# A change to a kernel

A Trainium2 kernel in raw Bass. Each change is traced through the code before it is run; then its result is given, and at the end why.

## The inputs

The reference program's inputs, by name, type and shape:

~~~text
L0_attn_x: float32 [8, 256, 128]
L0_attn_Wq: float32 [128, 128]
L0_attn_bq: float32 [128]
L0_attn_Wkd: float32 [128, 64]
L0_attn_bkd: float32 [64]
L0_attn_Wku: float32 [32, 256]
L0_attn_bku: float32 [256]
L0_attn_Wo: float32 [128, 128]
L0_attn_bo: float32 [128]
L0_ffn_shared_w1: float32 [512, 128]
L0_ffn_shared_b1: float32 [512]
L0_ffn_shared_w2: float32 [128, 512]
L0_ffn_shared_b2: float32 [128]
L0_ffn_router_w: float32 [8, 128]
L0_ffn_router_b: float32 [8]
L0_ffn_spec_w1: float32 [8, 512, 128]
L0_ffn_spec_b1: float32 [8, 512]
L0_ffn_spec_w2: float32 [8, 128, 512]
L0_ffn_spec_b2: float32 [8, 128]
L0_c: float32 [8, 128]
L0_wmod: float32 [128, 768]
L1_attn_alpha: float32 [1, 1, 128]
L1_attn_fc_w: float32 [128, 128]
L1_attn_fc_b: float32 [128]
L1_attn_fc_r_w: float32 [128, 128]
L1_attn_fc_r_b: float32 [128]
L1_attn_fc_i_w: float32 [128, 128]
L1_attn_fc_i_b: float32 [128]
L1_attn_fc_gate_w: float32 [128, 128]
L1_attn_fc_gate_b: float32 [128]
L1_attn_norm_w: float32 [128]
L1_attn_norm2_w: float32 [128]
L1_attn_mlp_gate_w: float32 [384, 128]
L1_attn_mlp_gate_b: float32 [384]
L1_attn_mlp_fc_w: float32 [384, 128]
L1_attn_mlp_fc_b: float32 [384]
L1_attn_out_w: float32 [128, 384]
L1_attn_out_b: float32 [128]
L1_ffn_Wg: float32 [128, 8]
L1_ffn_W1: float32 [8, 128, 256]
L1_ffn_W3: float32 [8, 128, 256]
L1_ffn_W2: float32 [8, 256, 128]
L1_c: float32 [8, 128]
L1_wmod: float32 [128, 768]
~~~

## The kernel

This version passes the check below. Parts that the changes do not touch are left out, as marked.

~~~python
import concourse.bass as bass
from concourse import mybir
from contextlib import ExitStack
TOK, D, BATCHES, SEQ = 2048, 128, 8, 256
BLK, NBLK = 512, 4
HEADS, HD, GROUPS = 16, 8, 4
UNITS = BATCHES * GROUPS
E0, F0 = 9, 512
E1, F1 = 8, 256
SCALE = HD ** -0.5
MASKED = -1e30
VECS = dict(bo=1, bq=4, bk=4, q_sign=1, q_keep=1, k_sign=1, k_keep=1, b1=4 * E0, pb=4, gb=3, fb=3,
# ... lines 13 to 22 left out
def build(nc, xT, wmod, vecs, mats, kmats, rows, b2, w0, w1, comb0, comb1, outT):
# ... lines 24 to 26 left out
    with ctx:
# ... lines 28 to 31 left out
        def f(ap):
            return ap.bitcast(f32)
        def blk(tile, t, n=BLK):
            return tile[:, t * n:(t + 1) * n]
        X = sb("X", [128, TOK])
        HN = sb("HN", [128, TOK])
        HH = sb("HH", [128, TOK], r32)
        HL = sb("HL", [128, TOK], r32)
        XC = sb("XC", [128, TOK])
        STAT = sb("STAT", [128, TOK])
        AR = sb("AR", [128, 17408])
        RA = sb("RA", [128, 8192], r32)
        WS = sb("WS", [128, 1024])
        WH = sb("WH", [128, 2, 1024], r32)
        WL = sb("WL", [128, 2, 1024], r32)
        V = sb("V", [128, VN])
        M = sb("M", [128, MN])
        LH = sb("LH", [128, MATS["l1"]], r32)
        LL = sb("LL", [128, MATS["l1"]], r32)
        KM = sb("KM", [64, 640])
        ROWS = sb("ROWS", [128, 136])
        B2 = sb("B2", [E0, 128])
        MOD = sb("MOD", [128, 2, 6, 8])
        MC = sb("MC", [128, 2, 2, 8])
        GS = sb("GS", [128, 2, 2, 8])
        GA = sb("GA", [128, 2, 2, 8])
        MG = sb("MG", [128, 2, 2, 8])
        BI = sb("BI", [128, 2, 4])
        SC = sb("SC", [128, 16])
        CON = sb("CON", [128, 4])
        OND = sb("OND", [128, 128])
        IDF = sb("IDF", [128, 128])
        IDB = sb("IDB", [128, 128], bf16)
        MKQ = sb("MKQ", [128, 128], bf16)
        MKK = sb("MKK", [128, 128], bf16)
        SP = sb("SP", [128, 4])
        PS = ctx.enter_context(nc.psum_tensor("PS", [128, 8, 512], f32))
        def vec(name, i=0):
            return V[:, VAT[name] + i:VAT[name] + i + 1]
        def mat(name, i=0, n=128):
            return M[:, MAT_AT[name] + i * n:MAT_AT[name] + (i + 1) * n]
# ... lines 73 to 77 left out
        VX = (HH, HL)
# ... lines 79 to 89 left out
        MP = sb("MP", [128, 2, 128])
        OT = sb("OT", [128, 2, 256])
        SU = sb("SU", [128, 2, 256])
        G = AR[:, 0:2048].rearrange("p (c n) -> p c n", c=4)
        SG = AR[:, 2048:3072].rearrange("p (c n) -> p c n", c=2)
        YW = AR[:, 3072:4096].rearrange("p (r n) -> p r n", r=2)
        ACC = AR[:, 4096:6144]
        WB = AR[:, 6144:10240].rearrange("p (r n) -> p r n", r=2)
        CT = AR[:, 10240:12288]
        GH = RA[:, 0:4096].rearrange("p (r c n) -> p r c n", r=2, c=4)
        GL = RA[:, 4096:8192].rearrange("p (r c n) -> p r c n", r=2, c=4)
        R_, I_, GATE, HS, A_, SA = (AR[:, 2048 * i:2048 * (i + 1)] for i in range(6))
        H2 = AR[:, 12288:14336]
# ... lines 103 to 107 left out
        COMB = sb("COMB", [128, 16, E0])
        in_x, in_vec, in_mod, in_mats, in_k, in_rows = map(
            sem, ("in_x", "in_vec", "in_mod", "in_mats", "in_k", "in_rows"))
        const_done, ident_done, silu_done, mod_psum, mod_done, gate_done, sp_done = map(
            sem, ("const_done", "ident_done", "silu_done", "mod_psum", "mod_done", "gate_done", "sp_done"))
        mean_done, cen_done, sq_done, var_done, lnv_done, rstd_done, nrm_done, hn_done, hh_done, hl_done = map(
            sem, ("mean_done", "cen_done", "sq_done", "var_done", "lnv_done", "rstd_done", "nrm_done",
                  "hn_done", "hh_done", "hl_done"))
        x_upd, y_scaled = sem("x_upd"), sem("y_scaled")
# ... lines 117 to 136 left out
        moe = [moe_sems(0), moe_sems(1)]
# ... lines 138 to 143 left out
        def centred(k):
            return {0: 0, 1: 1, 2: 2, 5: 3}[k]
        def split_at(k):
            return {1: 0, 3: 1, 4: 2, 5: 3}[k]
# ... lines 148 to 185 left out
        def _(gp):
# ... lines 187 to 210 left out
            def split_weights(n, e, slot, width):
                s = moe[n]
                gp.tensor_scalar(WH[:, slot, 0:width], WS[:, 0:width], 1.0, 0.0, ALU.mult, ALU.add)\
                  .then_inc(s["split"], 1)
                gp.wait_ge(s["split"], 2 * e + 1)
                gp.tensor_tensor(out=WL[:, slot, 0:width], in0=WS[:, 0:width], in1=f(WH[:, slot, 0:width]),
                                 op=ALU.subtract).then_inc(s["split"], 1)
            def split_hidden(k, src):
                for t in range(NBLK):
                    if k in (3, 4):
                        gp.wait_ge(nrm_done, 4 * k + t + 1)
                    else:
                        gp.wait_ge(hn_done, 8 * centred(k) + 2 * t + 2)
                    gp.tensor_scalar(blk(HH, t), blk(src, t), 1.0, 0.0, ALU.mult, ALU.add).then_inc(hh_done, 1)
            def experts(n, ne, width):
                s = moe[n]
                def acc(m, t, e=None):
                    gp.wait_ge(s["ymul"], m + 1)
                    if e is not None:
                        gp.wait_ge(s["w_in"], 16 * (e + 1))
                    if not isinstance(m, int) or m > 0:
                        gp.wait_ge(s["acc"], m)
                    gp.tensor_tensor(out=blk(ACC, t), in0=blk(ACC, t), in1=YW[:, t % 2, :], op=ALU.add)\
                      .then_inc(s["acc"], 1)
                gp.wait_ge(s["acc_init"], 4)
# ... lines 236 to 239 left out
                with gp.Fori(1, 3) as it:
                    for u in range(8):
                        acc(8 * it + u, u % 4, 2 * it + 2 + u // 4 if u % 4 == 3 else None)
                        if u % 4 == 3:
                            split_weights(n, 2 * it + 2 + u // 4, u // 4, width)
                for m in range(24, 4 * ne):
                    acc(m, m % 4, 8 if m == 27 and ne == 9 else None)
                    if m == 27 and ne == 9:
                        split_weights(n, 8, 0, width)
            def lower(n, n0):
                for h in range(2):
                    if h == 0:
                        gp.wait_ge(exp_done, 3 * n + 2)
# ... lines 253 to 256 left out
                    gp.tensor_tensor(out=lower_of(n0, h), in0=PR[:, n0 % 2, 2 * h:2 * h + 2, :],
                                     in1=f(PH[:, n0 % 2, 2 * h:2 * h + 2, :]), op=ALU.subtract)\
                      .then_inc(lower_done, 1)
            for n in range(4):
                lower(n, n)
            with gp.Fori(0, 3) as it:
                for u in range(8):
                    lower(8 * it + 4 + u, 4 + u)
# ... lines 265 to 274 stand in the diff
                gp.wait_ge(moe[1]["w_in"], 16 * (e + 1))
                split_weights(1, e, e, 768)
            split_hidden(3, XC)
            split_hidden(4, XC)
            for t in range(NBLK):
                for c in range(3):
# ... lines 281 to 284 left out
                    gp.tensor_scalar(GH[:, t % 2, c, :], PF[:, c, :], 1.0, 0.0, ALU.mult, ALU.add)\
                      .then_inc(ph_done, 1)
            split_hidden(5, HN)
            gp.wait_ge(x_upd, 12)
            gp.memset(ACC, 0.0).then_inc(moe[1]["acc_init"], 4)
            experts(1, E1, 768)
        @block.scalar
        def _(act):
            def norm_stats(k, src):
                eps = CON[:, 1:2] if k in (3, 4) else CON[:, 0:1]
                def square(t):
                    if k in (0, 1, 2, 5):
                        act.wait_ge(cen_done, 4 * centred(k) + t + 1)
                    elif k == 3:
                        act.wait_ge(hn_done, 16 + 2 * t + 2)
                    else:
                        act.wait_ge(hs2_done, t + 1)
                    if k > 0:
                        act.wait_ge(nrm_done, 4 * (k - 1) + t + 1)
# ... lines 304 to 310 stand in the diff
                for t in range(NBLK):
                    square(t)
                    if t > 0:
                        inverse(t - 1)
                inverse(NBLK - 1)
            def router_exp(n):
                s = moe[n]
# ... lines 318 to 321 left out
            act.activation(SP[:, 0:1], vec("alpha"), ACT.Abs).then_inc(sp_done, 1)
# ... lines 323 to 326 left out
            act.activation(SP[:, 2:3], SP[:, 1:2], ACT.Ln, bias=CON[:, 2:3]).then_inc(sp_done, 1)
            norm_stats(0, XC)
            for t in range(NBLK):
# ... lines 330 to 332 left out
            def evac_proj(n, g):
# ... lines 334 to 336 left out
                act.activation(QT[:, :], PS[:, 6, 0:256], ACT.Identity, bias=vec("bq", g)).then_inc(qk_evac, 1)
                act.activation(KT[:, :], PS[:, 6, 256:512], ACT.Identity, bias=vec("bk", g)).then_inc(qk_evac, 1)
                act.wait_ge(qk_evac, 4 * n + 2)
                act.activation(QR, QT[:, :], ACT.Copy, scale=vec("q_sign")).then_inc(qk_evac, 1)
                act.activation(KR, KT[:, :], ACT.Copy, scale=vec("k_sign")).then_inc(qk_evac, 1)
            def exps(n, n0):
                for h in range(2):
# ... lines 344 to 346 left out
                    for out in (PR, PH)[:2 - h]:
                        act.activation(out[:, n0 % 2, 2 * h:2 * h + 2, :], PS[:, 2 + 2 * h:4 + 2 * h, 0:384],
                                       ACT.Exp, scale=SCALE).then_inc(exp_done, 1)
            def evac_out(n, n0):
                act.wait_ge(pv_done, n + 1)
                if n0 >= 2:
                    act.wait_ge(on_done, n - 1)
# ... lines 354 to 385 left out
            def gelus(m, m0, e):
                for c in range(4):
# ... lines 388 to 394 left out
                    bias = BI[:, m0 // 4 % 2, c:c + 1]
# ... lines 396 to 418 left out
            for t in range(NBLK):
                act.wait_ge(p1_done, t + 1)
                act.activation(blk(A_, t), blk(R_, t), ACT.Exp, scale=SP[:, 3:4]).then_inc(a_done, 1)
            for t in range(NBLK):
                act.wait_ge(sa_done, 2 * t + 2)
                act.activation(blk(SA, t), blk(SA, t), ACT.Sqrt, bias=CON[:, 2:3]).then_inc(sqrt_done, 1)
            norm_stats(4, H2)
            for t in range(NBLK):
                for c in range(3):
# ... lines 428 to 431 left out
                    act.activation(GG[:, c, :], PS[:, c, :], ACT.Gelu, bias=vec("gb", c)).then_inc(gg_done, 1)
            norm_stats(5, XC)
            router_exp(1)
            s1 = moe[1]
            def silus(m, m0):
                for c in range(2):
                    act.wait_ge(s1["h"], 2 * m + c + 1)
                    if m0 >= 1:
                        act.wait_ge(s1["prod"], 2 * m - 2 + c + 1)
                    act.activation(SG[:, c, :], PS[:, c, :], ACT.Silu).then_inc(s1["act"], 1)
                for c in range(2):
                    act.wait_ge(s1["prod"], 2 * m + c + 1)
                    if m0 >= 2:
                        act.wait_ge(s1["y"], m - 1)
                    act.activation(GH[:, m0 % 2, c, :], G[:, c, :], ACT.Copy).then_inc(s1["gh"], 1)
            for m in range(8):
                silus(m, m)
            with act.Fori(1, 4) as it:
                for u in range(8):
# ... lines 451 to 491 stand in the diff
                lg, e, k1, k2, e2, w = (RT[k][:, :, :] for k in ("lg", "e", "k1", "k2", "e2", "w"))
                m, m1, km1, m2, km2, den = (RM[k][:, :] for k in ("m", "m1", "km1", "m2", "km2", "den"))
                prio = V[:, VAT["prio"]:VAT["prio"] + 8].unsqueeze(1).to_broadcast([128, 16, 8])
                def each(x):
                    return x.unsqueeze(2).to_broadcast([128, 16, 8])
                def link(ins, name="rstep"):
                    count[0] += name == "rstep"
                    ins.then_inc(s[name], 1)
# ... lines 500 to 506 stand in the diff
                    dve.tensor_tensor(out=lg, in0=lp, in1=rb, op=ALU.add).then_inc(s["lg"], 1)
                else:
                    dve.tensor_copy(lg, lp).then_inc(s["lg"], 1)
                dve.wait_ge(s["lg"], 1)
                dve.tensor_reduce(m, lg, axis=AX.X, op=ALU.max).then_inc(s["lg"], 1)
                dve.wait_ge(s["lg"], 2)
                dve.tensor_tensor(out=lg, in0=lg, in1=each(m), op=ALU.subtract).then_inc(s["lg"], 1)
                dve.wait_ge(s["exps"], 1)
                link(dve.tensor_reduce(m1, e, axis=AX.X, op=ALU.max))
                link(dve.tensor_tensor(out=k1, in0=e, in1=each(m1), op=ALU.is_equal))
                link(dve.tensor_tensor(out=k1, in0=k1, in1=prio, op=ALU.mult))
                link(dve.tensor_reduce(km1, k1, axis=AX.X, op=ALU.max))
                link(dve.tensor_tensor(out=k1, in0=k1, in1=each(km1), op=ALU.is_equal))
                link(dve.scalar_tensor_tensor(out=e2, in0=k1, scalar=-2.0, in1=e, op0=ALU.mult, op1=ALU.add))
                link(dve.tensor_reduce(m2, e2, axis=AX.X, op=ALU.max))
                link(dve.tensor_tensor(out=k2, in0=e2, in1=each(m2), op=ALU.is_equal))
                link(dve.tensor_tensor(out=k2, in0=k2, in1=prio, op=ALU.mult))
                link(dve.tensor_reduce(km2, k2, axis=AX.X, op=ALU.max))
                link(dve.tensor_tensor(out=k2, in0=k2, in1=each(km2), op=ALU.is_equal))
                link(dve.tensor_tensor(out=k1, in0=k1, in1=k2, op=ALU.add))
                link(dve.tensor_tensor(out=w, in0=k1, in1=e, op=ALU.mult))
                link(dve.tensor_tensor(out=den, in0=m1, in1=m2, op=ALU.add))
                link(dve.reciprocal(den, den))
# ... lines 530 to 538 stand in the diff
                if m0 >= 2:
                    dve.wait_ge(s["acc"], m - 1)
                t = m0 % 4
                dve.tensor_tensor(out=YW[:, m0 % 2, :], in0=PS[:, 4 + m0 % 2, :],
                                  in1=WB[:, slot, t * BLK:(t + 1) * BLK], op=ALU.mult).then_inc(s["ymul"], 1)
            dve.wait_ge(mod_psum, 1)
            mp = PS[:, 7, 0:96].rearrange("p (l i b) -> p l i b", l=2, i=6)
            dve.tensor_copy(MOD[:, :, :, :], mp).then_inc(mod_done, 1)
            dve.tensor_scalar(MC[:, :, :, :], mp[:, :, 1::3, :], 1.0, None, ALU.add).then_inc(mod_done, 1)
            dve.wait_ge(mod_done, 2)
            gates = MOD[:, :, 2::3, :]
            dve.tensor_scalar(GS[:, :, :, :], gates, 0.0, 2.0, ALU.is_ge, ALU.mult).then_inc(gate_done, 1)
            for layer in range(2):
                dve.scalar_tensor_tensor(out=GA[:, layer, :, :], in0=gates[:, layer, :, :], scalar=-1.0,
                                         in1=gates[:, layer, :, :], op0=ALU.mult, op1=ALU.max)\
# ... lines 554 to 557 left out
            dve.scalar_tensor_tensor(out=MG[:, :, :, :].rearrange("p l w b -> p (l w b)"),
                                     in0=GS[:, :, :, :].rearrange("p l w b -> p (l w b)"), scalar=-1.0,
                                     in1=GA[:, :, :, :].rearrange("p l w b -> p (l w b)"),
                                     op0=ALU.add, op1=ALU.mult).then_inc(gate_done, 1)
            dve.wait_ge(sp_done, 3)
            dve.scalar_tensor_tensor(out=SP[:, 3:4], in0=vec("alpha"), scalar=0.0, in1=SP[:, 2:3],
# ... lines 564 to 571 stand in the diff
                dve.tensor_tensor(out=VALL[:, 4 * j:4 * j + 4, :],
                                  in0=PS[:, 4 + j, :].rearrange("p (i c) -> p i c", i=4),
                                  in1=ROWS[:, 0:128].unsqueeze(1).to_broadcast([128, 4, 128]), op=ALU.add)\
                   .then_inc(vall_done, 1)
            def join(n, g):
# ... lines 577 to 579 left out
                dve.scalar_tensor_tensor(out=QX[:, g, :], in0=QT[:, :], scalar=vec("q_keep"), in1=f(QR),
                                         op0=ALU.mult, op1=ALU.add).then_inc(qx_ready, 1)
                dve.scalar_tensor_tensor(out=KX[:, g, :], in0=KT[:, :], scalar=vec("k_keep"), in1=f(KR),
                                         op0=ALU.mult, op1=ALU.add).then_inc(qx_ready, 1)
            nmv = NM[:, :].rearrange("p (q j) -> p q j", q=2)
            def maxima(n, n0, h):
# ... lines 586 to 588 left out
                for q, keys in enumerate((slice(0, 128), slice(128, 384))):
                    dve.tensor_reduce(nmv[:, q, 2 * h:2 * h + 2], PS[:, 0:2, keys], axis=AX.X, op=ALU.max,
                                      negate=True).then_inc(max_done, 1)
            def spread_max(n, n0):
                dve.wait_ge(max_done, 4 * n + 4)
# ... lines 594 to 598 left out
                dve.tensor_tensor(out=MP[:, :, 25::32], in0=nmv, in1=f(NMH).rearrange("p (q j) -> p q j", q=2),
                                  op=ALU.subtract).then_inc(mp_ready, 1)
# ... lines 601 to 606 left out
            def spread_sum(n, n0):
                if n0 == 0:
                    dve.wait_ge(ot_done, n + 1)
                dve.stream_shuffle(SU[:, n0 % 2, :], OT[:, n0 % 2, :], [16] * 32).then_inc(su_done, 1)
            def divide(n, n0, it):
                dve.wait_ge(rsx_done, n + 1)
                if n0 + 1 < UNITS:
                    dve.wait_ge(ot_done, n + 2)
                if n0 >= 1:
                    dve.wait_ge(on_done, n)
                dve.tensor_tensor(out=ON[:, n0 % 4, bass.ds((2 * it + n0 // 4) * SEQ, SEQ)],
                                  in0=OT[:, n0 % 2, :], in1=SU[:, n0 % 2, :], op=ALU.mult).then_inc(on_done, 1)
            def place_values(b, b0):
# ... lines 620 to 625 left out
                for kt in range(2):
                    own = VALL[:, bass.ds(2 * b + kt, 1), :].rearrange("p a (h c) -> p (a h) c", c=8)
                    dve.tensor_tensor(out=values_of(kt, 8, 16), in0=own, in1=f(values_of(kt, 0, 8)),
                                      op=ALU.subtract).then_inc(vx_ready, 1)
            def upper(n, n0):
                dve.wait_ge(exp_done, 3 * n + 3)
# ... lines 632 to 634 left out
            def step(n0, it=0):
# ... lines 636 to 650 left out
                if n0 + 3 < UNITS:
# ... lines 652 to 664 left out
            for n in range(4):
                step(n)
            with dve.Fori(0, 3) as it:
                for u in range(8):
# ... lines 669 to 694 stand in the diff
                    if m0 >= 2:
# ... lines 696 to 703 stand in the diff
                for u in range(8):
                    lower0(8 * it + u + 1, 9 + u)
                    moe_scale(s, 8 * it + u, 8 + u, it, u // 4)
            for m in range(32, 36):
# ... lines 708 to 718 stand in the diff
                dve.wait_ge(sa_done, 2 * t + 1)
                dve.tensor_scalar(blk(SA, t), blk(SA, t), -1.0, -1.0, ALU.mult, ALU.max).then_inc(sa_done, 1)
            for t in range(NBLK):
                dve.wait_ge(p1_done, 12 + t + 1)
                dve.tensor_tensor(out=blk(HS, t), in0=blk(HS, t), in1=blk(I_, t), op=ALU.mult).then_inc(hsi_done, 1)
            for t in range(NBLK):
                dve.wait_ge(hsi_done, t + 1)
                dve.wait_ge(sqrt_done, t + 1)
                dve.tensor_tensor(out=blk(HS, t), in0=blk(HS, t), in1=blk(SA, t), op=ALU.mult).then_inc(s_ready, 1)
            for t in range(NBLK):
                dve.wait_ge(s_ready, t + 1)
                for b in (2 * t, 2 * t + 1):
                    dve.tensor_tensor_scan(out=blk(I_, b, SEQ), data0=blk(A_, b, SEQ), data1=blk(HS, b, SEQ),
                                           initial=0.0, op0=ALU.mult, op1=ALU.add).then_inc(scan_done, 1)
                dve.wait_ge(scan_done, 2 * t + 2)
# ... lines 734 to 741 stand in the diff
                    dve.wait_ge(gg_done, i + 1)
                    if t >= 1:
                        dve.wait_ge(pl_done, i - 2)
                    dve.scalar_tensor_tensor(out=PF[:, c, :], in0=PS[:, 3 + c, :], scalar=vec("fb", c),
                                             in1=GG[:, c, :], op0=ALU.add, op1=ALU.mult).then_inc(pf_done, 1)
                for c in range(3):
                    i = 3 * t + c
                    dve.wait_ge(ph_done, i + 1)
                    dve.tensor_tensor(out=GL[:, t % 2, c, :], in0=PF[:, c, :], in1=f(GH[:, t % 2, c, :]),
                                      op=ALU.subtract).then_inc(pl_done, 1)
            def mlp_out(t):
                dve.wait_ge(z_psum, t + 1)
                dve.scalar_tensor_tensor(out=blk(XC, t), in0=PS[:, 6 + t % 2, :], scalar=vec("outb"),
                                         in1=blk(H2, t), op0=ALU.add, op1=ALU.add).then_inc(z_done, 1)
                dve.wait_ge(z_done, t + 1)
                for b in (2 * t, 2 * t + 1):
                    ins = dve.scalar_tensor_tensor(out=blk(X, b, SEQ), in0=blk(XC, b, SEQ),
                                                   scalar=MG[:, 1, 0, b:b + 1], in1=blk(X, b, SEQ),
                                                   op0=ALU.mult, op1=ALU.add)
                ins.then_inc(x_upd, 1)
            mlp_mid(0)
            for t in range(NBLK):
# ... lines 764 to 773 stand in the diff
                    dve.wait_ge(s1["act"], 2 * m + c + 1)
                    if m0 >= 1:
                        dve.wait_ge(s1["lo"], 2 * m - 2 + c + 1)
                    dve.tensor_tensor(out=G[:, c, :], in0=PS[:, 2 + c, :], in1=SG[:, c, :], op=ALU.mult)\
                       .then_inc(s1["prod"], 1)
                for c in range(2):
                    dve.wait_ge(s1["gh"], 2 * m + c + 1)
                    if m0 >= 2:
                        dve.wait_ge(s1["y"], m - 1)
                    dve.tensor_tensor(out=GL[:, m0 % 2, c, :], in0=G[:, c, :], in1=f(GH[:, m0 % 2, c, :]),
                                      op=ALU.subtract).then_inc(s1["lo"], 1)
            middle1(0, 0)
            for m in range(8):
                middle1(m + 1, m + 1)
                moe_scale(s1, m, m, m // 8, m // 4 % 2)
            with dve.Fori(1, 3) as it:
                for u in range(8):
                    middle1(8 * it + u + 1, 9 + u)
                    moe_scale(s1, 8 * it + u, 8 + u, it, u // 4)
            for m in range(24, 32):
# ... lines 794 to 836 stand in the diff
                for i in range(6):
                    mm = pe.matmul(PS[:, 7, 48 * layer + 8 * i:48 * layer + 8 * i + 8],
                                   WMOD[:, 768 * layer + 128 * i:768 * layer + 128 * i + 128],
# ... lines 840 to 848 stand in the diff
                pe.matmul(PS[0:64, t, :], mat("wkd", 0, 64), blk(HN, t), start=True, stop=True)\
                  .then_inc(kd_done, 1)
            pe.wait_ge(in_k, 16)
            for i in range(16):
                if i % 4 == 0:
                    pe.wait_ge(lat_done, i // 4 + 1)
                mm = pe.matmul(PS[:, 4 + i // 4, 128 * (i % 4):128 * (i % 4) + 128],
                               LAT[:, 128 * i:128 * i + 128], KM[:, 512:640], start=True, stop=True)
                if i % 4 == 3:
                    mm.then_inc(v_psum, 1)
            def project(n, n0, it):
                g, cols = n0 % 4, bass.ds((2 * it + n0 // 4) * SEQ, SEQ)
                if n0 >= 1:
                    pe.wait_ge(qk_evac, 4 * n)
                pe.matmul(PS[:, 6, 0:256], mat("wq", g), HN[:, cols], start=True, stop=True)
# ... lines 864 to 869 left out
            def scores(n, n0, h):
                g = n0 % 4
                if h == 0:
                    pe.wait_ge(qx_ready, 2 * n + 2)
                    if n0 >= 1:
                        pe.wait_ge(max_done, 4 * n)
                else:
                    pe.wait_ge(max_done, 4 * n + 2)
# ... lines 878 to 881 left out
                for j in range(2):
                    mm = pe.matmul(diagonal(j), IDB[:, :], mask(MKQ), start=False, stop=True)
                mm.then_inc(s_done, 1)
            def scores_t(n, n0, h):
# ... lines 886 to 888 left out
                if n0 >= 1:
                    pe.wait_ge(exp_done, 3 * n - 1 + h)
# ... lines 891 to 896 left out
                for j in range(2):
                    mm = pe.matmul(diagonal(2 + 2 * h + j), IDB[:, :], mask(MKK), start=False, stop=True)
                mm.then_inc(st_done, 1)
            def values(n, n0, it):
                pe.wait_ge(lower_done, 2 * n + 2)
                pe.wait_ge(vx_ready, 4 * (2 * it + n0 // 4) + 4)
                if n0 >= 1:
                    pe.wait_ge(ot_done, n)
                if n0 + 2 < UNITS:
                    pe.wait_ge(qm_ready, n + 3)
                for j in range(4):
                    at = 128 * (4 * (n0 % 4) + j) + 96 - 32 * j
                    for i, part in enumerate((PH[:, n0 % 2, j, :], lower_of(n0, j // 2)[:, j % 2, :])):
                        first, last = i == j == 0, i == 1 and j == 3
                        pe.matmul(PS[:, 7, 0:256], VX[0][:, at:at + 128], part[:, 0:256],
                                  start=first, stop=False)
                        mm = pe.matmul(PS[:, 7, 128:256], VX[1][:, at:at + 128], part[:, 256:384],
                                       start=False, stop=last)
                mm.then_inc(pv_done, 1)
            def maxima_t(n, n0):
# ... lines 917 to 919 left out
                for q in range(2):
                    mm = pe.transpose(PS[:, 7, 256 + 128 * q:384 + 128 * q], MP[:, q, :], IDF[:, :])
                mm.then_inc(mt_done, 1)
# ... lines 923 to 955 left out
            for n in range(1, 4):
                step(n)
            with pe.Fori(0, 3) as it:
                for u in range(8):
# ... lines 960 to 980 stand in the diff
                w = slice(128 * c, 128 * c + 128)
                if m0 >= 1:
                    pe.wait_ge(s["act"], 2 * (4 * m - 3 + c))
                three(PS[:, c, :], WH[:, slot, w], WL[:, slot, w], blk(HH, t), blk(HL, t), True, True)\
                    .then_inc(s["h"], 1)
            def output0(m, m0, c):
                slot = m0 // 4 % 2
                w = slice(512 + 128 * c, 640 + 128 * c)
                pe.wait_ge(s["lo"], 4 * m + c + 1)
                if c == 0 and m0 >= 2:
                    pe.wait_ge(s["ymul"], m - 1)
                mm = three(PS[:, 4 + m0 % 2, :], WH[:, slot, w], WL[:, slot, w], GH[:, m0 % 2, c, :],
# ... lines 993 to 1020 stand in the diff
                w = slice(128 * p, 128 * p + 128)
                pe.wait_ge(hl_done, 4 + t + 1)
                if i >= 8:
                    pe.wait_ge(p1_done, i - 7)
                elif i >= 4:
                    pe.wait_ge(lnv_done, 16)
# ... lines 1027 to 1033 stand in the diff
                    pe.wait_ge(hl_done, 8 + t + 1)
                    if t >= 1:
                        pe.wait_ge(pf_done, i - 2)
                    for which in range(2):
                        w = slice(512 + 384 * which + 128 * c, 640 + 384 * which + 128 * c)
                        mm = three(PS[:, 3 * which + c, :], LH[:, w], LL[:, w], blk(HH, t), blk(HL, t), True, True)
                    mm.then_inc(mlp_psum, 1)
            def mlp_output(t):
                if t >= 2:
                    pe.wait_ge(z_done, t - 1)
                for c in range(3):
                    pe.wait_ge(pl_done, 3 * t + c + 1)
                    w = slice(1280 + 128 * c, 1408 + 128 * c)
                    mm = three(PS[:, 6 + t % 2, :], LH[:, w], LL[:, w], GH[:, t % 2, c, :], GL[:, t % 2, c, :],
                               c == 0, c == 2)
                mm.then_inc(z_psum, 1)
            pe.wait_ge(lnv_done, 20)
            mlp_hidden(0)
            for t in range(NBLK):
# ... lines 1053 to 1062 stand in the diff
                if m0 >= 1:
                    pe.wait_ge(s1["act"], 2 * m - 1 + c)
                    pe.wait_ge(s1["prod"], 2 * m - 1 + c)
                for which in range(2):
                    w = slice(256 * which + 128 * c, 256 * which + 128 * c + 128)
                    mm = three(PS[:, 2 * which + c, :], WH[:, slot, w], WL[:, slot, w], blk(HH, t), blk(HL, t),
                               True, True)
                mm.then_inc(s1["h"], 1)
            def output1(m, m0, c):
                slot = m0 // 4 % 2
                w = slice(512 + 128 * c, 640 + 128 * c)
                pe.wait_ge(s1["lo"], 2 * m + c + 1)
                if c == 0 and m0 >= 2:
                    pe.wait_ge(s1["ymul"], m - 1)
                mm = three(PS[:, 4 + m0 % 2, :], WH[:, slot, w], WL[:, slot, w], GH[:, m0 % 2, c, :],
                           GL[:, m0 % 2, c, :], c == 0, c == 1)
                if c == 1:
                    mm.then_inc(s1["y"], 1)
            def step1(m, m0, e_next, ahead=True):
                if ahead and m0 % 4 == 3:
                    pe.wait_ge(s1["split"], 2 * e_next + 2)
# ... lines 1084 to 1087 left out
            pe.wait_ge(hl_done, 16)
            pe.wait_ge(s1["split"], 2)
            pe.wait_ge(s1["ct"], 4)
# ... lines 1091 to 1172 left out
    for n, ne in enumerate((E0, E1)):
# ... lines 1174 to 1178 left out
~~~

## The check

Each version is built for the chip and then run in the instruction-level simulator with its race detector on. The run must end, and the outputs must be finite and agree with the reference within bounds. A version can fail by a data race, a semaphore race, a deadlock, NaN or inf, wrong values, a read of memory that it has not written, or a refusal by the build. The simulator fills memory that was never written with NaN and refuses most reads of bytes that still belong to an earlier tile.

## Change 1, to the kernel above

~~~diff
--- before.py
+++ after.py
@@ -265,10 +265,15 @@
             for n in range(28, UNITS):
                 lower(n, n)
             gp.wait_ge(pv_done, UNITS)
-            for e in range(2):
-                gp.wait_ge(moe[0]["w_in"], 16 * (e + 1))
-                split_weights(0, e, e, 1024)
+            gp.wait_ge(moe[0]["w_in"], 16)
+            split_weights(0, 0, 0, 1024)
             split_hidden(1, HN)
+            for c in range(4):
+                gp.wait_ge(moe[0]["act"], 2 * (c + 1))
+                gp.tensor_tensor(out=GL[:, 0, c, :], in0=G[:, c, :], in1=f(GH[:, 0, c, :]), op=ALU.subtract)\
+                  .then_inc(moe[0]["lo"], 1)
+            gp.wait_ge(moe[0]["w_in"], 32)
+            split_weights(0, 1, 1, 1024)
             experts(0, E0, 1024)
             gp.wait_ge(moe[0]["y"], 4 * E0)
             for e in range(2):
@@ -304,7 +309,7 @@
                     act.activation(blk(STAT, t), blk(src, t), ACT.Square).then_inc(sq_done, 1)
                 def inverse(t):
                     act.wait_ge(var_done, 4 * k + t + 1)
-                    act.activation(blk(STAT, t), PS[:, 4 + t, :], ACT.Ln, bias=eps).then_inc(lnv_done, 1)
+                    act.activation(blk(STAT, t), PS[:, 4 + t % 2, :], ACT.Ln, bias=eps).then_inc(lnv_done, 1)
                     act.wait_ge(lnv_done, 4 * k + t + 1)
                     act.activation(blk(STAT, t), blk(STAT, t), ACT.Exp, scale=-0.5).then_inc(rstd_done, 1)
                 act.preload_act_table_set("natural_log_exp_and_others")
@@ -451,41 +456,36 @@
                     silus(8 * it + u, 8 + u)
         @block.vector
         def _(dve):
-            def centre(k):
-                for t in range(NBLK):
-                    dve.wait_ge(mean_done, 4 * centred(k) + t + 1)
-                    dve.tensor_tensor(out=blk(XC, t), in0=blk(X, t), in1=PS[:, t, :], op=ALU.subtract)\
-                       .then_inc(cen_done, 1)
-            def normalise(k):
+            def centre(k, t):
+                dve.wait_ge(mean_done, 4 * centred(k) + t + 1)
+                dve.tensor_tensor(out=blk(XC, t), in0=blk(X, t), in1=PS[:, t, :], op=ALU.subtract)\
+                   .then_inc(cen_done, 1)
+            def normalise(k, t):
                 layer, which = k // 2 if k < 5 else 1, {0: 0, 1: 1, 2: 0, 5: 1}[k]
-                for t in range(NBLK):
-                    dve.wait_ge(rstd_done, 4 * k + t + 1)
-                    dve.tensor_tensor(out=blk(HN, t), in0=blk(XC, t), in1=blk(STAT, t), op=ALU.mult)\
-                       .then_inc(nrm_done, 1)
-                    dve.wait_ge(nrm_done, 4 * k + t + 1)
-                    for b in (2 * t, 2 * t + 1):
-                        dve.tensor_scalar(blk(HN, b, SEQ), blk(HN, b, SEQ), MC[:, layer, which, b:b + 1],
-                                          MOD[:, layer, 3 * which, b:b + 1], ALU.mult, ALU.add)\
-                           .then_inc(hn_done, 1)
-            def rms(k, src, weight):
-                for t in range(NBLK):
-                    dve.wait_ge(rstd_done, 4 * k + t + 1)
-                    dve.scalar_tensor_tensor(out=blk(XC, t), in0=blk(src, t), scalar=vec(weight),
-                                             in1=blk(STAT, t), op0=ALU.mult, op1=ALU.mult)\
-                       .then_inc(nrm_done, 1)
-            def rest(k, src):
-                for t in range(NBLK):
-                    dve.wait_ge(hh_done, 4 * split_at(k) + t + 1)
-                    dve.tensor_tensor(out=blk(HL, t), in0=blk(src, t), in1=f(blk(HH, t)), op=ALU.subtract)\
-                       .then_inc(hl_done, 1)
-            def residual_acc(n, s, ne):
-                for t in range(NBLK):
-                    dve.wait_ge(s["acc"], 4 * ne - 3 + t)
-                    for b in (2 * t, 2 * t + 1):
-                        ins = dve.scalar_tensor_tensor(out=blk(X, b, SEQ), in0=blk(ACC, b, SEQ),
-                                                       scalar=MG[:, n, 1, b:b + 1], in1=blk(X, b, SEQ),
-                                                       op0=ALU.mult, op1=ALU.add)
-                    ins.then_inc(x_upd, 1)
+                dve.wait_ge(rstd_done, 4 * k + t + 1)
+                dve.tensor_tensor(out=blk(HN, t), in0=blk(XC, t), in1=blk(STAT, t), op=ALU.mult)\
+                   .then_inc(nrm_done, 1)
+                dve.wait_ge(nrm_done, 4 * k + t + 1)
+                for b in (2 * t, 2 * t + 1):
+                    dve.tensor_scalar(blk(HN, b, SEQ), blk(HN, b, SEQ), MC[:, layer, which, b:b + 1],
+                                      MOD[:, layer, 3 * which, b:b + 1], ALU.mult, ALU.add)\
+                       .then_inc(hn_done, 1)
+            def rms(k, src, weight, t):
+                dve.wait_ge(rstd_done, 4 * k + t + 1)
+                dve.scalar_tensor_tensor(out=blk(XC, t), in0=blk(src, t), scalar=vec(weight),
+                                         in1=blk(STAT, t), op0=ALU.mult, op1=ALU.mult)\
+                   .then_inc(nrm_done, 1)
+            def rest(k, src, t):
+                dve.wait_ge(hh_done, 4 * split_at(k) + t + 1)
+                dve.tensor_tensor(out=blk(HL, t), in0=blk(src, t), in1=f(blk(HH, t)), op=ALU.subtract)\
+                   .then_inc(hl_done, 1)
+            def residual_acc(n, s, ne, t):
+                dve.wait_ge(s["acc"], 4 * ne - 3 + t)
+                for b in (2 * t, 2 * t + 1):
+                    ins = dve.scalar_tensor_tensor(out=blk(X, b, SEQ), in0=blk(ACC, b, SEQ),
+                                                   scalar=MG[:, n, 1, b:b + 1], in1=blk(X, b, SEQ),
+                                                   op0=ALU.mult, op1=ALU.add)
+                ins.then_inc(x_upd, 1)
             def route(n, ne):
                 s = moe[n]
                 count = [0]
@@ -500,7 +500,7 @@
                     if name == "rstep":
                         dve.wait_ge(s[name], count[0])
                 dve.wait_ge(s["logits"], 1)
-                lp = PS[:, 0, 0:128].rearrange("p (i e) -> p i e", e=8)
+                lp = PS[:, 6, 0:128].rearrange("p (i e) -> p i e", e=8)
                 if n == 0:
                     rb = ROWS[:, 128:136].unsqueeze(1).to_broadcast([128, 16, 8])
                     dve.wait_ge(in_rows, 32)
@@ -530,9 +530,11 @@
                 dve.tensor_tensor(out=COMB[:, :, 0:8], in0=w, in1=each(den), op=ALU.mult).then_inc(s["comb"], 1)
                 if ne == 9:
                     dve.memset(COMB[:, :, 8:9], 1.0).then_inc(s["comb"], 1)
+            def routes_in(n, ne):
+                s = moe[n]
                 for t in range(NBLK):
                     dve.wait_ge(s["combT"], t + 1)
-                    dve.tensor_copy(CT[0:ne, t * BLK:(t + 1) * BLK], PS[0:ne, t, :]).then_inc(s["ct"], 1)
+                    dve.tensor_copy(CT[0:ne, t * BLK:(t + 1) * BLK], PS[0:ne, 6 + t % 2, :]).then_inc(s["ct"], 1)
             def moe_scale(s, m, m0, pair, slot):
                 dve.wait_ge(s["y"], m + 1)
                 dve.wait_ge(s[f"wb_in{slot}"], 16 * (pair + 1))
@@ -564,8 +566,11 @@
                                      op0=ALU.max, op1=ALU.add).then_inc(sp_done, 1)
             dve.wait_ge(sp_done, 4)
             dve.tensor_scalar(SP[:, 3:4], SP[:, 3:4], -8.0, None, ALU.mult).then_inc(sp_done, 1)
-            centre(0)
-            normalise(0)
+            centre(0, 0)
+            for t in range(NBLK):
+                if t < 3:
+                    centre(0, t + 1)
+                normalise(0, t)
             dve.wait_ge(in_rows, 32)
             for j in range(4):
                 dve.wait_ge(v_psum, j + 1)
@@ -669,26 +674,40 @@
                     step(4 + u, it)
             for n in range(28, UNITS):
                 step(n)
-            divide(29, 29, 0)
-            spread_sum(30, 30)
-            divide(30, 30, 0)
-            spread_sum(31, 31)
-            divide(31, 31, 0)
-            for t in range(NBLK):
+            def attended(t):
                 dve.wait_ge(wo_done, t + 1)
                 for b in (2 * t, 2 * t + 1):
                     dve.tensor_scalar(blk(XC, b, SEQ), PS[:, t, (b % 2) * SEQ:(b % 2 + 1) * SEQ], vec("bo"),
                                       MG[:, 0, 0, b:b + 1], ALU.add, ALU.mult).then_inc(y_scaled, 1)
                 dve.wait_ge(y_scaled, 2 * t + 2)
                 dve.tensor_tensor(out=blk(X, t), in0=blk(X, t), in1=blk(XC, t), op=ALU.add).then_inc(x_upd, 1)
-            centre(1)
-            normalise(1)
-            rest(1, HN)
+            divide(29, 29, 0)
+            spread_sum(30, 30)
+            attended(0)
+            divide(30, 30, 0)
+            spread_sum(31, 31)
+            attended(1)
+            divide(31, 31, 0)
+            attended(2)
+            centre(1, 0)
+            centre(1, 1)
+            centre(1, 2)
+            normalise(1, 0)
+            normalise(1, 1)
+            attended(3)
+            rest(1, HN, 0)
+            centre(1, 3)
+            normalise(1, 2)
+            rest(1, HN, 1)
+            rest(1, HN, 2)
+            normalise(1, 3)
+            rest(1, HN, 3)
             route(0, E0)
             s = moe[0]
-            for t in range(NBLK):
+            routes_in(0, E0)
+            def bias_sum(t):
                 dve.wait_ge(s["b2_psum"], t + 1)
-                dve.tensor_copy(blk(ACC, t), PS[:, 4 + t, :]).then_inc(s["acc_init"], 1)
+                dve.tensor_copy(blk(ACC, t), PS[:, 6 + t % 2, :]).then_inc(s["acc_init"], 1)
             def lower0(m, m0):
                 for c in range(4):
                     dve.wait_ge(s["act"], 2 * (4 * m + c + 1))
@@ -696,8 +715,12 @@
                         dve.wait_ge(s["y"], m - 1)
                     dve.tensor_tensor(out=GL[:, m0 % 2, c, :], in0=G[:, c, :], in1=f(GH[:, m0 % 2, c, :]),
                                       op=ALU.subtract).then_inc(s["lo"], 1)
-            lower0(0, 0)
-            for m in range(8):
+            dve.wait_ge(s["lo"], 4)
+            lower0(1, 1)
+            for t in range(NBLK):
+                bias_sum(t)
+            moe_scale(s, 0, 0, 0, 0)
+            for m in range(1, 8):
                 lower0(m + 1, m + 1)
                 moe_scale(s, m, m, m // 8, m // 4 % 2)
             with dve.Fori(1, 4) as it:
@@ -708,11 +731,17 @@
                 if m < 35:
                     lower0(m + 1, m + 1)
                 moe_scale(s, m, m, 4, 0)
-            residual_acc(0, s, E0)
-            centre(2)
-            normalise(2)
-            rms(3, HN, "norm")
-            rest(3, XC)
+            for t in range(NBLK):
+                residual_acc(0, s, E0, t)
+            for t in range(NBLK):
+                centre(2, t)
+            for t in range(NBLK):
+                normalise(2, t)
+            for t in range(NBLK):
+                rms(3, HN, "norm", t)
+                if t >= 1:
+                    rest(3, XC, t - 1)
+            rest(3, XC, 3)
             for t in range(NBLK):
                 dve.wait_ge(a_done, t + 1)
                 dve.tensor_tensor(out=blk(SA, t), in0=blk(A_, t), in1=blk(A_, t), op=ALU.mult).then_inc(sa_done, 1)
@@ -734,8 +763,11 @@
                 dve.tensor_tensor(out=blk(H2, t), in0=blk(I_, t), in1=blk(GATE, t), op=ALU.mult).then_inc(hs2_mul, 1)
                 dve.wait_ge(hs2_mul, t + 1)
                 dve.tensor_tensor(out=blk(H2, t), in0=blk(H2, t), in1=blk(HN, t), op=ALU.add).then_inc(hs2_done, 1)
-            rms(4, H2, "norm2")
-            rest(4, XC)
+            for t in range(NBLK):
+                rms(4, H2, "norm2", t)
+                if t >= 1:
+                    rest(4, XC, t - 1)
+            rest(4, XC, 3)
             def mlp_mid(t):
                 for c in range(3):
                     i = 3 * t + c
@@ -764,10 +796,15 @@
                 if t < 3:
                     mlp_mid(t + 1)
                 mlp_out(t)
-            centre(5)
-            normalise(5)
-            rest(5, HN)
+            for t in range(NBLK):
+                centre(5, t)
+            for t in range(NBLK):
+                normalise(5, t)
+                if t >= 1:
+                    rest(5, HN, t - 1)
+            rest(5, HN, 3)
             route(1, E1)
+            routes_in(1, E1)
             s1 = moe[1]
             def middle1(m, m0):
                 for c in range(2):
@@ -794,43 +831,44 @@
                 if m < 31:
                     middle1(m + 1, m + 1)
                 moe_scale(s1, m, m, m // 8, m // 4 % 2)
-            residual_acc(1, s1, E1)
+            for t in range(NBLK):
+                residual_acc(1, s1, E1, t)
         @block.tensor
         def _(pe):
             def three(out, wh, wl, xh, xl, first, last):
                 pe.matmul(out, wh, xh, start=first, stop=False)
                 pe.matmul(out, wl, xh, start=False, stop=False)
                 return pe.matmul(out, wh, xl, start=False, stop=last)
-            def means(k):
-                for t in range(NBLK):
-                    if k == 0:
-                        pe.wait_ge(in_x, 16 * NBLK)
-                    else:
-                        pe.wait_ge(x_upd, 4 * centred(k) + t - 3)
-                    pe.matmul(PS[:, t, :], OND[:, :], blk(X, t), start=True, stop=True).then_inc(mean_done, 1)
-            def variances(k):
-                for t in range(NBLK):
-                    pe.wait_ge(sq_done, 4 * k + t + 1)
-                    pe.matmul(PS[:, 4 + t, :], OND[:, :], blk(STAT, t), start=True, stop=True)\
-                      .then_inc(var_done, 1)
-            def router(n, name, ne):
+            def mean(k, t):
+                if k == 0:
+                    pe.wait_ge(in_x, 16 * NBLK)
+                else:
+                    pe.wait_ge(x_upd, 4 * centred(k) + t - 3)
+                pe.matmul(PS[:, t, :], OND[:, :], blk(X, t), start=True, stop=True).then_inc(mean_done, 1)
+            def variance(k, t):
+                pe.wait_ge(sq_done, 4 * k + t + 1)
+                if k > 0 or t >= 2:
+                    pe.wait_ge(lnv_done, 4 * k + t - 1)
+                pe.matmul(PS[:, 4 + t % 2, :], OND[:, :], blk(STAT, t), start=True, stop=True)\
+                  .then_inc(var_done, 1)
+            def router(n, t):
+                name = ("router", "wg")[n]
+                pe.wait_ge(hn_done, 8 * centred((1, 5)[n]) + 2 * t + 2)
+                for i in range(4 * t, 4 * t + 4):
+                    mm = pe.matmul(PS[:, 6, 8 * i:8 * i + 8], HN[:, 128 * i:128 * i + 128], mat(name, 0, 8),
+                                   start=True, stop=True)
+                if t == 3:
+                    mm.then_inc(moe[n]["logits"], 1)
+            def route_out(n, ne, t):
                 s = moe[n]
-                pe.wait_ge(cen_done, 4 * centred(1 if n == 0 else 5) + 4)
-                for i in range(16):
-                    if i % 4 == 0:
-                        pe.wait_ge(hn_done, 8 * centred(1 if n == 0 else 5) + i // 2 + 2)
-                    mm = pe.matmul(PS[:, 0, 8 * i:8 * i + 8], HN[:, 128 * i:128 * i + 128], mat(name, 0, 8),
-                                   start=True, stop=True)
-                mm.then_inc(s["logits"], 1)
-                return s
-            def routes_out(n, ne):
-                s = moe[n]
-                pe.wait_ge(s["comb"], 2 if ne == 9 else 1)
-                for i in range(16):
-                    mm = pe.transpose(PS[0:ne, i // 4, 128 * (i % 4):128 * (i % 4) + 128], COMB[:, i, 0:ne],
+                if t == 0:
+                    pe.wait_ge(s["comb"], 2 if ne == 9 else 1)
+                if t >= 2:
+                    pe.wait_ge(s["ct"], t - 1)
+                for i in range(4 * t, 4 * t + 4):
+                    mm = pe.transpose(PS[0:ne, 6 + t % 2, 128 * (i % 4):128 * (i % 4) + 128], COMB[:, i, 0:ne],
                                       IDF[:, :])
-                    if i % 4 == 3:
-                        mm.then_inc(s["combT"], 1)
+                mm.then_inc(s["combT"], 1)
             pe.wait_ge(in_mod, 16)
             pe.wait_ge(silu_done, 1)
             for layer in range(2):
@@ -840,9 +878,11 @@
                                    SC[:, 8 * layer:8 * layer + 8], start=True, stop=True)
             mm.then_inc(mod_psum, 1)
             pe.wait_ge(const_done, 4)
-            means(0)
+            for t in range(NBLK):
+                mean(0, t)
             pe.wait_ge(mod_done, 2)
-            variances(0)
+            for t in range(NBLK):
+                variance(0, t)
             pe.wait_ge(in_mats, 16)
             for t in range(NBLK):
                 pe.wait_ge(hn_done, 2 * t + 2)
@@ -960,21 +1000,38 @@
                     step(4 + u, it)
             for n in range(28, UNITS):
                 step(n)
-            values(31, 31, 0)
-            for t in range(NBLK):
-                pe.wait_ge(on_done, 32)
+            def out_proj(t):
+                pe.wait_ge(on_done, 8 * t + 8)
+                pe.wait_ge(max_done, 4 * UNITS)
+                if t >= 2:
+                    pe.wait_ge(exp_done, 3 * UNITS - 1)
                 for g in range(4):
                     mm = pe.matmul(PS[:, t, :], mat("wo", g), ON[:, g, t * BLK:(t + 1) * BLK],
                                    start=(g == 0), stop=(g == 3))
                 mm.then_inc(wo_done, 1)
-            means(1)
-            variances(1)
-            router(0, "router", E0)
-            routes_out(0, E0)
+            out_proj(0)
+            values(31, 31, 0)
+            out_proj(1)
+            out_proj(2)
+            mean(1, 0)
+            mean(1, 1)
+            pe.wait_ge(exp_done, 3 * UNITS)
+            variance(1, 0)
+            mean(1, 2)
+            variance(1, 1)
+            out_proj(3)
+            variance(1, 2)
+            mean(1, 3)
+            for t in range(3):
+                router(0, t)
+            variance(1, 3)
+            router(0, 3)
             s = moe[0]
-            for t in range(NBLK):
-                pe.wait_ge(s["ct"], t + 1)
-                pe.matmul(PS[:, 4 + t, :], B2[:, :], CT[0:E0, t * BLK:(t + 1) * BLK], start=True, stop=True)\
+            def bias_out(t):
+                pe.wait_ge(s["ct"], 4)
+                if t >= 2:
+                    pe.wait_ge(s["acc_init"], t - 1)
+                pe.matmul(PS[:, 6 + t % 2, :], B2[:, :], CT[0:E0, t * BLK:(t + 1) * BLK], start=True, stop=True)\
                   .then_inc(s["b2_psum"], 1)
             def hidden0(m, m0, c):
                 slot, t = m0 // 4 % 2, m0 % 4
@@ -993,28 +1050,40 @@
                            GL[:, m0 % 2, c, :], c == 0, c == 3)
                 if c == 3:
                     mm.then_inc(s["y"], 1)
-            def step0(m, m0, e_next, ahead=True):
+            def step0(m, m0, e_next, ahead=True, between=None):
                 if ahead and m0 % 4 == 3:
                     pe.wait_ge(s["split"], 2 * e_next + 2)
                 for c in range(4):
                     if ahead:
                         hidden0(m + 1, m0 + 1, c)
                     output0(m, m0, c)
+                    if between:
+                        between(c)
+            def routes_between(c):
+                if c >= 1:
+                    route_out(0, E0, c - 1)
+                if c == 3:
+                    route_out(0, E0, 3)
+            def biases_between(c):
+                bias_out(c)
             pe.wait_ge(hl_done, 4)
             pe.wait_ge(s["split"], 2)
-            pe.wait_ge(s["acc_init"], 4)
             for c in range(4):
                 hidden0(0, 0, c)
-            for m in range(8):
+            step0(0, 0, 1, between=routes_between)
+            step0(1, 1, 1, between=biases_between)
+            for m in range(2, 8):
                 step0(m, m, m // 4 + 1)
             with pe.Fori(1, 4) as it:
                 for u in range(8):
                     step0(8 * it + u, 8 + u, 2 * it + u // 4 + 1)
             for m in range(32, 36):
                 step0(m, m, 8, ahead=m < 35)
-            means(2)
-            variances(2)
-            variances(3)
+            for t in range(NBLK):
+                mean(2, t)
+            for k in (2, 3):
+                for t in range(NBLK):
+                    variance(k, t)
             pe.wait_ge(l1_split, 2)
             for i in range(16):
                 p, t = i // 4, i % 4
@@ -1027,7 +1096,8 @@
                 three(PS[:, i % 8, :], LH[:, w], LL[:, w], blk(HH, t), blk(HL, t), True, True)\
                     .then_inc(p1_psum, 1)
             pe.wait_ge(p1_done, 16)
-            variances(4)
+            for t in range(NBLK):
+                variance(4, t)
             def mlp_hidden(t):
                 for c in range(3):
                     i = 3 * t + c
@@ -1053,10 +1123,14 @@
                 if t < 3:
                     mlp_hidden(t + 1)
                 mlp_output(t)
-            means(5)
-            variances(5)
-            router(1, "wg", E1)
-            routes_out(1, E1)
+            for t in range(NBLK):
+                mean(5, t)
+            for t in range(NBLK):
+                variance(5, t)
+            for t in range(NBLK):
+                router(1, t)
+            for t in range(NBLK):
+                route_out(1, E1, t)
             s1 = moe[1]
             def hidden1(m, m0, c):
                 slot, t = m0 // 4 % 2, m0 % 4
~~~

### Trace

1. Hunks in order.
 - gp: expert 1's split moves after a new GL loop that reads G and GH slot 0 and increments `lo` four times.
 - act: Ln reads bank `4 + t % 2`.
 - dve: helpers become per-block; logits move to bank 6, and `routes_in` and `bias_sum` read banks 6/7.
 - dve order: attention tail interleaved with `attended`, `centre`, `normalise`, `rest`; `lower0(0, 0)` gone; bias sums after `lower0(1, 1)`; rms/rest interleaved.
 - pe: variances in banks 4/5 with an `lnv_done` wait; `out_proj` split around `values(31)`; routes and biases run between the steps of m=0 and m=1.

2. Variance banks. `variance(k, t)` waits `lnv_done >= 4 * k + t - 1`, and each Ln gives one increment. For k=0, t=2 the value is 1, which is Ln(0), the last reader of bank 4. For k=1, t=0 it is 3, Ln(0,2); t=1 needs 4, Ln(0,3). For k=4, t=3 it is 18, Ln(4,1). Act runs square 0, square 1, inverse 0, square 2, so Ln(0) never needs variance 2. Banks 4/5 had other users too, among them exps h=1 (closed by `exp_done, 3 * UNITS`), p1 (closed by `p1_done, 16`), and moe outputs (closed through `acc`, `x_upd`, `cen_done`, `sq_done`).

3. k=0 start. DVE does centre 0, centre 1, normalise 0, centre 2, normalise 1. Normalise 0 needs inverse 0, which follows square 1, which needs `cen_done` 2: present. Normalise 1 follows square 2, `cen_done` 3: present. Banks 0-3 are rewritten by the kd matmuls only after `hn_done 2t+2`, behind centre t.

4. `out_proj` against live attention. Bank 0 and 1 readers are the maxima: four increments a unit, so `4 * UNITS` = 128 covers all. Banks 2/3 are read by exps h=0, whose second increment for unit 31 is 3*31+2 = 95 = `3 * UNITS - 1`. ON block t holds two batches, eight units, so `8 * t + 8` covers its writers. Could `out_proj(0)` before `values(31)` lock? DVE reaches `attended(0)` with 30 units divided, so `on_done` is past 8; the max wait rests on earlier steps. `divide(30)` wants `ot_done` 32, hence `values(31)`, which PE reaches without `attended`. `spread_sum(30)` follows `divide(29)`, which waited `ot_done` 31.

5. Tail order, both queues by hand. PE: out 1, out 2, mean 0, mean 1, var 0, mean 2, var 1, out 3, var 2, mean 3. DVE: attended 1, divide 31, attended 2, centre 0, 1, 2, normalise 0, 1, attended 3, rest 0, centre 3.
 - var 0 needs sq 5 from centre 0, available after wo 3. Centre 2 needs mean 2, behind var 0, which needs only centre 0.
 - normalise 1 needs inverse 1, which act runs after square 2 and before square 3; var 1 is ahead of out 3.
 - out 3 needs `on_done` 32, given by divide 31. attended 3 then gives x_upd 4 to mean 3; var 2 needs sq 7 and lnv 5, both free of attended 3.
 - rest 0 needs gp's `hh_done` 1, from `hn_done` 10, given by normalise 0.
 - normalise 2 needs inverse 2 after square 3, `cen_done` 8 from centre 3. PE routers 0 to 2 need `hn_done` 14, from normalise 2; then var 3 frees normalise 3. No cycle.

6. Means and shared data in that tail. `mean(1, t)` waits x_upd t+1, which follows `y_scaled` after the read of bank t. Centre 3 reads X after mean 3, itself behind x_upd 4, so this DVE read after write has a semaphore chain. XC's other possible aliases are in lines left out.

7. Router. The removed `cen_done` wait guarded bank 0; logits are now in bank 6, whose QT/KT reads are behind `qx_ready`, waited by PE's scores. Bank 7's last reader, evac 31, is behind `ot_done`, divide 31 and `out_proj(3)`. Route 0 overwrites logits only after `comb`; route 2 and 3 wait `ct` 1 and 2. For layer 1, bank 6 was read by `mlp_out`, behind x_upd 12.

8. `lo` has two incrementers. Can a wait be met by mixed increments? gp gives 1..4; DVE has `dve.wait_ge(s["lo"], 4)` before `lower0(1, 1)`, so 5 onward is DVE alone and ordered. gp waits `act` 2, 4, 6, 8, the same formula as `lower0` at m=0. GL bytes in RA: gelu 0 follows hidden 0, behind `hl_done` 4 and all attention matmuls. DVE's m=2 write waits y 1. Subtraction into r32 on gp matches the form of WL; all SBUF, so legal there. Act's own waits in gelus are left out.

9. PE m=0. It no longer waits `acc_init` 4. Banks 0-3 are free after centres, behind `hl_done` 4; bank 4/5 Lns likewise. c=0: hidden0(1,0) waits act 2, output waits lo 1. c=1: route 0 waits comb. c=3: hidden0(1,3) act 8, output lo 4, routes 2 and 3 need ct 1 and 2 from `routes_in`, which DVE runs before its `lo` wait. gp's four steps need act only, and act's router exponent needs DVE's `lg`, before any of this. No cycle.

10. PE m=1. hidden0(2,0) waits act 10; output lo 5 from `lower0(1, 1)`, whose last wait act 16 is met by hidden0(1,3) in the previous step. bias 0 waits ct 4, bank 6 then read out. bias 2 waits acc_init 1; DVE gives it after lower 1, which needs only earlier work; bias 3 waits 2. The accumulating outputs stay in banks 4/5, so the intervening starts in 6/7 clear nothing of theirs. output0(2,0) waits ymul 1, after DVE's bias sums.

11. gp expert 1. `split_weights(0, 1, 1, 1024)` waits w_in 32 and split 3; PE needs split 4 only at m=3, and gp gets past its lo loop without m=1. `experts` still waits acc_init 4, so ACC is written before the first add. The sync engine's waits are left out, but the printed needs form no cycle for either order of CT and expert 1's weight traffic.

12. Later interleaves. rms t then rest t-1: gp's split waits nrm in the same order, so counts match `4 * split_at(k) + t + 1`. HL and XC overwrites for k=4 sit behind p1_done and rstd. Layer 1's ct, combT and banks 0-5 follow the same counts; middle passes of the Fori loops keep their lines, and the last, m=35, keeps `ahead=m < 35`.

13. No fault stands. The riskiest new access is gp's GL write with the shared `lo`, closed by `dve.wait_ge(s["lo"], 4)`; next is `out_proj` over live score banks, closed by the `max_done` and `exp_done` waits. The forecast is a pass, with some doubt left for unseen aliases.

Verdict before the run: it passes the check (chance of passing: 80 in 100).

### Result

The version passed the check.

## Why change 1 passed

A near version failed with a data race:

~~~text
RaceCondition: Single-core race (core 0)
READ(HN) without proper synchronization with prior op WRITE(HN) which is DVE instruction #733, but this READ is only synchronized with DVE instructions through #732.
Prior Instruction I-3762 : DVE TensorTensor wait:S[rstd_done]>=11 out=[dt.float32@HN_set+1024:[[2048, 128], [1, 512]]] in=[dt.float32@XC_set+1024:[[2048, 128], [1, 512]], dt.float32@STAT_set+1024:[[2048, 128], [1, 512]]] op=AluOpType.mult  update:S[nrm_done]++1
[cut]
~~~

From that version to this one:

~~~diff
--- before.py
+++ after.py
@@ -738,10 +738,8 @@
             for t in range(NBLK):
                 normalise(2, t)
+            for t in range(NBLK):
+                rms(3, HN, "norm", t)
                 if t >= 1:
-                    rms(3, HN, "norm", t - 1)
-                if t >= 2:
-                    rest(3, XC, t - 2)
-            rms(3, HN, "norm", 3)
-            rest(3, XC, 2)
+                    rest(3, XC, t - 1)
             rest(3, XC, 3)
             for t in range(NBLK):
~~~

The tightest place is `nrm_done`, one counter raised by both `normalise` and `rms`. A wait on it is sound only while increments come in the order its formula assumes. Before k=2 it stands at 8. Here all four `normalise(2, t)` run first and raise it to 9, 10, 11, 12, so `dve.wait_ge(nrm_done, 4 * k + t + 1)` names its own multiply. Only then does `rms(3, HN, "norm", t)` give 13 to 16.

The near version put `rms(3, HN, "norm", t - 1)` inside the normalise loop. Recounted, rms for block 0 gave 11 and `normalise(2, 2)` gave 12, yet it waited only for 11. The message agrees: the prior write has `wait:S[rstd_done]>=11`, which is 4*2+2+1, at HN+1024, block 2. It is #733, and sync reaches only #732, the position of that rms. The reader is not named; it is likely the following `tensor_scalar` in `normalise(2, 2)`. The separate rms loop here prevents this.

The rule comes from the code's counts and the message. The Trainium skill's VectorE page adds that the DRAIN does not make a same-engine read-after-write safe. The message shows only this race; the near version's interleaved rest was not judged separately.

On a chip. No chip run of this version is shown, and a pass in the simulator leaves that open.

The trace in hindsight. The forecast rested on the traced wait chains, with step 12 nearest to the deciding place. It checked "gp's split waits nrm in the same order" but did not set the k=2 multiplies beside the k=3 rms on `nrm_done`, where the order must be 9 to 12 and then 13 to 16. Steps 8 and 11 named left-out lines (act's waits in gelus, sync's waits), and step 6 left XC's aliases open; the pass settles these for the simulator only.

To carry over. When per-block helpers on one engine are interleaved and two of them raise the same semaphore, recount every wait's target against the new order of increments, waits on the engine's own writes included.
